# A change to a kernel

A Trainium2 kernel in raw Bass. Each change is traced through the code before it is run; then its result is given, and at the end why.

## The inputs

From the reference program:

~~~python
kernel_name = 'mk_sandwich_d1_jaxref_r8_2d8a92'
~~~

The reference program's inputs, by name, type and shape:

~~~text
L0_attn_x: float32 [2, 1024, 128]
L0_attn_w_in: float32 [384, 128]
L0_attn_kernel_offsets: float32 [16, 16]
L0_attn_kernel_amplitudes: float32 [16, 16]
L0_attn_kernel_sharpness: float32 [16, 16]
L0_ffn_ln1_w: float32 [128]
L0_ffn_ln1_b: float32 [128]
L0_ffn_w_qkv: float32 [128, 384]
L0_ffn_w_proj: float32 [128, 128]
L0_ffn_ln2_w: float32 [128]
L0_ffn_ln2_b: float32 [128]
L0_ffn_gate_w: float32 [128, 8]
L0_ffn_gate_b: float32 [8]
L0_ffn_w1: float32 [8, 128, 512]
L0_ffn_w2: float32 [8, 512, 128]
~~~

## The kernel

This version passes the check below. Parts that the changes do not touch are left out, as marked.

~~~python
import concourse.bass as bass
from concourse import mybir
from contextlib import ExitStack
import numpy as np
def sandwich_kernel(nc, x, w_in, offsets, amplitudes, sharpness, ln1_w, ln1_b, w_qkv, w_proj,
                    ln2_w, ln2_b, gate_w, gate_b, w1, w2, out):
    fp32, bf16 = mybir.dt.float32, mybir.dt.bfloat16
    ALU, ACT, AX = mybir.AluOpType, mybir.ActivationFunctionType, mybir.AxisListType
    B, L, D = x.shape
    P = 128
    T = B * L
    TT = T // P
    H = offsets.shape[0]
    NK = offsets.shape[1]
    DH = D // H
    SCALE = float(np.float32(1.0) / np.sqrt(np.float32(DH)))
    EPS = 1e-5
    E, _, HID = w1.shape
    HC = HID // P
    U = B * H
    QB = L // P
    N = 512
    G = T // N
    TG = N // P
# ... lines 25 to 31 stand in the diff
    SKW = 2 * L - 32
    VM = 32
    NS = (T - E) // P + E
    BODIES = -(-NS // 4)
    LAST = NS - 4 * (BODIES - 1)
    tokens_dram = nc.dram_tensor("tokens", (T, D), fp32, kind="Internal").ap()
# ... lines 38 to 43 stand in the diff
    with ExitStack() as ctx:
        def sb(name, shape, dt=fp32):
            return ctx.enter_context(nc.sbuf_tensor(name, shape, dt))
        def sem(name):
            return ctx.enter_context(nc.semaphore(name))
        x_res = sb("x_res", [P, TT, D])
        y_res = sb("y_res", [P, TT, D])
        norm = sb("norm", [P, TT, D])
        feat = sb("feat", [P, T])
        v_nat = sb("v_nat", [P, TT, D])
        q_rows = sb("q_rows", [P, 2, T], bf16)
        k_rows = sb("k_rows", [P, 2, T], bf16)
        tables = sb("tables", [P, 4096])
        bias_tab = tables[:, 0:2 * TAW].rearrange("p (s c) -> p s c", s=2)
        more_rows = sb("more_rows", [P, 2, 2, T], bf16)
        skew = feat[:, :].bitcast(bf16).rearrange("p (s c) -> p s c", s=2)
        no_use = [y_res[:, n * TG:(n + 1) * TG, :].rearrange("p t d -> p (t d)").bitcast(bf16) for n in range(2)]
# ... lines 61 to 67 stand in the diff
        bias_rest = prob_mem[:, 6144 + N:6144 + 2 * N]
        bias_parts = prob_mem[:, 7168:7168 + 3 * N // 2].bitcast(bf16).rearrange("p (t n) -> p t n", t=3)
        parts = prob_mem[:, 8192:14336].bitcast(bf16).rearrange("p (s t n) -> p s t n", s=2, t=3)
        rest = prob_mem[:, 14336:16384].rearrange("p (r s n) -> p r s n", r=2, s=2)
        WE = 2 * HID
        at = [0]
        def inside(n):
            at[0] += n
            return prob_mem[:, at[0] - n:at[0]]
# ... lines 77 to 84 left out
        o_ring = sb("o_ring", [P, 2, L // 4])
# ... lines 86 to 95 left out
        amp_sel = sb("amp_sel", [P, 2, VM])
        ident = sb("ident", [P, P])
        ident_b = sb("ident_b", [P, P], bf16)
        eps_col = sb("eps_col", [P, 1])
        order = sb("order", [P, E])
        stats = sb("stats", [P, TT, 6])
        meanvar = sb("meanvar", [P, TT, 2])
# ... lines 103 to 109 stand in the diff
        max_parts = sb("max_parts", [P, 2, 3 * QB], bf16)
        max_rows = sb("max_rows", [3 * QB, 2, P], bf16)
        gate = sb("gate", [P, TT, E])
        gate_max = sb("gate_max", [P, TT, 1])
        onehot = sb("onehot", [P, TT + 1, E], bf16)
        before = sb("before", [P, P], bf16)
# ... lines 116 to 140 left out
        expert_u = sb("expert_u", [P, NS], mybir.dt.uint32)
        token_u = sb("token_u", [P, NS], mybir.dt.uint32)
        bank = ctx.enter_context(nc.psum_tensor("bank", [P, 8, N], fp32))
# ... lines 144 to 150 stand in the diff
        bias_loaded = sem("bias_loaded")
        w_in_loaded = sem("w_in_loaded")
        weights_loaded = sem("weights_loaded")
# ... lines 154 to 179 left out
        q_mm = [sem(f"q{a}_mm") for a in range(2)]
        k_mm = [sem(f"k{a}_mm") for a in range(2)]
        v_mm = [sem(f"v{a}_mm") for a in range(2)]
# ... lines 183 to 187 left out
        parts_stored = [sem(f"parts{a}_stored") for a in range(2)]
        first_loaded = [sem(f"first{a}_loaded") for a in range(2)]
        qk_loaded = [[sem(f"qk{a}_loaded{s}") for s in range(4)] for a in range(2)]
# ... lines 191 to 194 left out
        sa_done = [sem(f"sa{a}_done") for a in range(2)]
        max_done = [sem(f"max{a}_done") for a in range(2)]
        sb_done = [sem(f"sb{a}_done") for a in range(2)]
        exp_done = [sem(f"exp{a}_done") for a in range(2)]
# ... lines 199 to 207 stand in the diff
        mrow_stored = [sem(f"mrow{a}_stored") for a in range(2)]
        mrow_loaded = [[sem(f"mrow{a}_loaded{s}") for s in range(2)] for a in range(2)]
        proj_mm = sem("proj_mm")
# ... lines 211 to 235 left out
        past_wait_dve = sem("past_wait_dve")
# ... lines 237 to 242 left out
        def norm_group_out(eng, n, g):
            eng.wait_ge(ln_out_dve, dve_tiles_before(n) + (g + 1) * (TG - ACT_TILES[n]))
            eng.wait_ge(ln_out_act, act_tiles_before(n) + (g + 1) * ACT_TILES[n])
        WARM = 12
        MAX_AT = 2
# ... lines 248 to 250 left out
        def entry(ul, kb, f):
            return ul * EU + 2 * kb + f + (kb > MAX_AT)
        def out_entry(ul):
            return ul * EU + OUT
        def b_bank(n):
            n %= EU * UB
            return SB[n % 3 if n < EU * UB - 1 else 1]
        def bank_user(n):
            m = n - 1
            while b_bank(m) is not b_bank(n):
# ... lines 261 to 277 stand in the diff
        @block.sync
        def _(sp):
            x_tiles = x.rearrange("b (t p) d -> p (b t) d", p=P)
            for g in range(G):
                sp.dma_start(x_res[:, g * TG:(g + 1) * TG, :], x_tiles[:, g * TG:(g + 1) * TG, :]).then_inc(x_loaded[g], 16)
# ... lines 283 to 289 left out
            sp.dma_start(gate_b_sb[:], bass.AP(gate_b.tensor, gate_b.offset, [[0, P], [1, E]])).then_inc(weights_loaded, 16)
            for n, v in enumerate((ln1_w, ln1_b, ln2_w, ln2_b)):
                sp.dma_start(ln_par[:, n:n + 1], v.rearrange("(d o) -> d o", o=1)).then_inc(weights_loaded, 16)
            def store_bias():
                sp.wait_ge(bias_out, 1)
                for c in range(4):
                    sp.dma_start(bias_dram[:, c * N:(c + 1) * N], bias_row[VM * c:VM * c + H, :]).then_inc(bias_stored, 16)
            def store_parts(a, groups):
                for g in groups:
# ... lines 299 to 307 left out
                    if a == 0 and g == 1:
                        sp.wait_ge(bias_stored, 16 * 4)
                        for half in range(2):
                            table_of(sp, 0, 0, half)
                        sp.wait_ge(bias_split, 4)
                        for c in range(4):
                            sp.dma_start(bp_dram[:, :, c * N:(c + 1) * N], bias_parts[VM * c:VM * c + H]).then_inc(bias_parts_stored, 16)
                sp.wait_ge(parts_stored[a], 16 * 4 * (groups[-1] + 1))
            def rows_of(a, h, slot, loaded, which=(0, 1), lo=0, hi=T):
# ... lines 317 to 327 stand in the diff
                store_parts(a, range(G // 2))
                rows_of(a, 0, 0, first_loaded[a], lo=0, hi=L)
                store_parts(a, range(G // 2, G))
                rows_of(a, 0, 0, qk_loaded[a][0], lo=L, hi=T)
# ... lines 332 to 338 left out
            def maxima_of(a, u, ul):
                sp.wait_ge(max_copied[a], u + 1)
                head_slot, b = (ul // B) % 4, ul % B
                sp.dma_start(maxima_dram[ul % 2], max_rows[:, ul % 2, :]).then_inc(mrow_stored[a], 16)
                sp.wait_ge(mrow_stored[a], 16 * (u + 1))
                maxima = maxima_dram[ul % 2].rearrange("(p q) c -> p (q c)", p=3)
# ... lines 345 to 350 stand in the diff
                    for ul in range(UB):
                        u = UB * i + ul
                        hl = ul // B
                        if a == 0 and not (last and hl >= 2):
# ... lines 355 to 362 stand in the diff
                        if first and ul < B:
                            rows_of(a, ul + 2, ul + 2, qk_loaded[a][ul + 2])
                        elif not (last and ul >= B):
                            if ul % B == 0:
                                sp.wait_ge(sb_done[a], 2 * QB * u)
                            rows_of(a, 4 * i + hl + 3, (hl + 3) % 4, qk_loaded[a][(hl + 3) % 4], which=(ul % B,))
                        if a == 1 and first:
                            experts_of(ul)
                body(0, first=True)
# ... lines 372 to 377 stand in the diff
            stage(1)
            token_tiles = tokens_dram.rearrange("(t p) d -> p t d", p=P)
            for g in range(G):
                norm_group_out(sp, 4, g)
                sp.dma_start(token_tiles[:, g * TG:(g + 1) * TG, :], norm[:, g * TG:(g + 1) * TG, :]).then_inc(tokens_stored, 16)
            sp.wait_ge(y_scattered, 16 * NS)
            moe_tiles = moe_dram[0:T].rearrange("(t p) d -> p t d", p=P)
            for g in range(G):
                sp.dma_start(norm[:, g * TG:(g + 1) * TG, :], moe_tiles[:, g * TG:(g + 1) * TG, :]).then_inc(y_loaded[g], 16)
            out_tiles = out.rearrange("b (t p) d -> p (b t) d", p=P)
            for g in range(G):
                sp.wait_ge(out_ready, g + 1)
                sp.dma_start(out_tiles[:, g * TG:(g + 1) * TG, :], norm[:, g * TG:(g + 1) * TG, :]).then_inc(out_stored, 16)
            sp.wait_ge(out_stored, 16 * G)
        @block.gpsimd
        def _(pool):
            steps = [0]
            def chain(ins):
                steps[0] += 1
                ins.then_inc(pool_step, 1)
# ... lines 398 to 401 left out
            chain(nc.gpsimd.affine_select(out=ident[:], in_=ident[:], compare_op=ALU.not_equal, fill=1.0, base=0,
                                          pattern=[[-1, P]], channel_multiplier=1))
            nc.gpsimd.tensor_copy(ident_b[:], ident[:]).then_inc(ident_ready, 1)
            nc.gpsimd.memset(eps_col[:], EPS).then_inc(ident_ready, 1)
            chain(nc.gpsimd.memset(amp_sel[:], 1.0))
            chain(nc.gpsimd.affine_select(out=amp_sel[:], in_=amp_sel[:], compare_op=ALU.is_ge, fill=0.0, base=0,
                                          pattern=[[P, 2], [-NK, VM]], channel_multiplier=1))
            nc.gpsimd.affine_select(out=amp_sel[:], in_=amp_sel[:], compare_op=ALU.is_ge, fill=0.0,
                                    base=NK - 1, pattern=[[-P, 2], [NK, VM]], channel_multiplier=-1).then_inc(mask_ready, 1)
# ... lines 411 to 415 left out
            chain(nc.gpsimd.memset(v_ring[:], 0.0))
            chain(nc.gpsimd.memset(v_ring[:, :, :, DH:DH + 1], 1.0))
            pool.sem_inc(ones_ready, 1)
# ... lines 419 to 425 stand in the diff
            pool.wait_ge(consts_ready, 2)
            chain(nc.gpsimd.memset(onehot[:], 0.0))
            chain(nc.gpsimd.memset(ones_b[:], 1.0))
            chain(nc.gpsimd.affine_select(out=before[:], in_=ones_b[:], compare_op=ALU.is_gt, fill=0.0, base=0,
                                          pattern=[[1, P]], channel_multiplier=-1))
            chain(nc.gpsimd.memset(lower[:], 1.0))
            chain(nc.gpsimd.affine_select(out=lower[:], in_=lower[:], compare_op=ALU.is_gt, fill=0.0, base=0,
                                          pattern=[[1, E], [-1, E]], channel_multiplier=0))
            for dst, pattern, base, per_row in ((tile_start, [[P, NS + 1]], 0, 0), (tile_no, [[1, NS]], 0, 0),
# ... lines 435 to 438 left out
            pool.sem_inc(moe_consts_ready, 1)
            def v_of(a, h, slot, wait):
                if wait:
                    pool.wait_ge(av_done[a], B * (h - 1))
                pool.sem_inc(past_wait_pool, 1)
                nc.gpsimd.tensor_copy(v_ring[:, slot, :, 0:DH],
                                      v_nat[:, :, bass.ds(h * DH, DH)]).then_inc(v_ready[a], 1)
# ... lines 446 to 453 left out
            def split_maxima(a, u, slot):
                pool.wait_ge(max_done[a], QB * (u + 1))
                m, r = unit_max[:, slot, :], max_rest[:, slot]
                hi, mid, lo = (max_parts[:, slot, n * QB:(n + 1) * QB] for n in range(3))
                pool.sem_inc(past_wait_pool, 1)
                nc.gpsimd.tensor_copy(hi, m).then_inc(split_step[a], 1)
                pool.wait_ge(split_step[a], 4 * u + 1)
                nc.gpsimd.tensor_tensor(mid, m, hi, ALU.subtract).then_inc(split_step[a], 1)
# ... lines 462 to 481 left out
            def add_odd_groups(dst, wait, added):
                for g in range(1, G, 2):
                    ts = slice(g * TG, (g + 1) * TG)
# ... lines 485 to 508 left out
        def _(act):
# ... lines 510 to 517 left out
            def projections(a):
                for g in range(G):
# ... lines 520 to 524 left out
                    nc.scalar.copy(parts[:, 1, 0, cols], bank[:, 5 + 2 * (g % 2), :]).then_inc(part_hi[a], 1)
                    act.wait_ge(v_mm[a], g + 1)
                    nc.scalar.copy(v_nat[:, g * TG:(g + 1) * TG, :],
                                   bank[:, g, :].rearrange("p (t d) -> p t d", t=TG)).then_inc(v_evac[a], 1)
                    for s in range(2):
                        act.wait_ge(part_rest[a], 2 * g + s + 1)
                        nc.scalar.copy(parts[:, s, 1, cols], rest[:, g % 2, s, :]).then_inc(part_mid[a], 1)
# ... lines 532 to 536 left out
            norm_part(0, x_res, norm)
            act.wait_ge(w_t_mm, 1)
            nc.scalar.copy(w_in_t[:].rearrange("p c d -> p (c d)"), bank[:, 4, 0:3 * D]).then_inc(w_t_ready, 1)
            act.wait_ge(sharp_ready, 2)
            for t in range(2):
# ... lines 542 to 551 stand in the diff
            for half in range(2):
                table_of(act, 1, 1, half)
# ... lines 554 to 578 stand in the diff
            norm_part(3, y_res, norm)
            projections(1)
            stage(1)
            norm_part(4, y_res, norm)
            for g in range(G // 2):
                act.wait_ge(tp_done, 3 * G + g + 1)
                nc.scalar.activation(feat[:, g * N:(g + 1) * N], bank[:, g, :], ACT.Identity, scale=ln_par[:, 2:3],
# ... lines 586 to 600 left out
        def _(dve):
            dve.wait_ge(bias_loaded, 48)
            nc.vector.tensor_scalar(neg_sharp[:], bias_par[:, 2, :], -1.0, None, ALU.mult).then_inc(sharp_ready, 1)
            dve.wait_ge(sharp_ready, 1)
            nc.vector.tensor_tensor(neg_sharp[:], neg_sharp[:], bias_par[:, 2, :], ALU.min).then_inc(sharp_ready, 1)
            def norm_stats(n, src, before=None):
                for t in range(TT):
                    if before and t % TG == 0:
                        before(t // TG)
                    nc.vector.bn_stats(stats[:, t, :], src[:, t, :]).then_inc(ln_stats, 1)
# ... lines 611 to 613 left out
            def norm_apply(n, src, dst, then=None, then_groups=range(G)):
# ... lines 615 to 619 left out
                for g in range(G):
                    for t in range(g * TG, (g + 1) * TG - ACT_TILES[n]):
                        nc.vector.tensor_scalar(dst[:, t, :], src[:, t, :], meanvar[:, t, 0:1], rstd[:, t:t + 1],
                                                ALU.subtract, ALU.mult).then_inc(ln_out_dve, 1)
# ... lines 624 to 630 left out
            for t in range(2):
                ins = nc.vector.tensor_scalar(amp_sel[:, t, :], amp_sel[:, t, :], bias_par[:, 1, t:t + 1], None, ALU.mult)
            ins.then_inc(amp_ready, 1)
            def feature_major(a, par=None, groups=range(G), banks=G, ready=feat_ready):
                for g in groups:
                    dve.wait_ge(tp_done, a * G + g + 1)
                    dst, src = feat[:, g * N:(g + 1) * N], bank[:, g % banks, :]
                    if par is None:
                        nc.vector.tensor_copy(dst, src).then_inc(ready, 1)
                    else:
                        nc.vector.tensor_scalar(dst, src, ln_par[:, par:par + 1], ln_par[:, par + 1:par + 2],
                                                ALU.mult, ALU.add).then_inc(ready, 1)
            def projections(a):
                for g in range(G):
                    cols = slice(g * N, (g + 1) * N)
                    for s in range(2):
# ... lines 647 to 649 left out
                        nc.vector.scalar_tensor_tensor(rest[:, g % 2, s, :], bank[:, 4 + 2 * (g % 2) + s, :], SCALE if s == 0 else 1.0,
                                                       parts[:, s, 0, cols], ALU.mult, ALU.subtract).then_inc(part_rest[a], 1)
# ... lines 652 to 654 left out
                                                ALU.subtract).then_inc(part_lo[a], 1)
                    if a == 0 and g == 0:
                        dve.wait_ge(bias_mm, 1)
# ... lines 658 to 673 stand in the diff
                if a == 0:
                    dve.sem_inc(past_wait_dve, 1)
                    tab = bias_tab[:, head_slot, qb * P + L - 1:qb * P + L]
                    bias = bass.AP(tab.tensor, tab.offset, [list(tab.ap[0]), [-1, L]])
                    nc.vector.tensor_tensor_reduce(out=no_use[qb % 2], in0=scores, in1=bias, scale=1.0, scalar=LEAST, op0=ALU.add,
# ... lines 679 to 689 stand in the diff
                for qb in range(QB):
# ... lines 691 to 698 stand in the diff
                        done = last and ul >= UB - AU
                        if a == 0 and ul % B == 0 and not done:
                            dve.wait_ge(tab_loaded[hl % 2], 32 * (2 * i + hl // 2 + 1))
# ... lines 702 to 723 stand in the diff
            norm_apply(1, norm, norm, add_x, range(0, G, 2))
            norm_stats(2, x_res, lambda g: dve.wait_ge(x_added[g % 2], g // 2 + 1))
            norm_apply(2, x_res, y_res)
            norm_stats(3, y_res, lambda g: norm_group_out(dve, 2, g))
            norm_apply(3, y_res, norm)
            dve.wait_ge(weights_loaded, 16 * 8)
# ... lines 730 to 739 stand in the diff
                nc.vector.tensor_tensor(y_res[:, ts, :], y_res[:, ts, :],
                                        bank[:, 2 + g, :].rearrange("p (t d) -> p t d", t=TG), ALU.add).then_inc(proj_added, 1)
                dve.wait_ge(proj_added, g + 1)
            norm_stats(4, y_res, add_projection)
            norm_apply(4, y_res, norm)
            feature_major(3, 2, range(G // 2, G), ready=gate_feat_ready)
            n = [0]
            def chain(ins):
                n[0] += 1
                ins.then_inc(gate_step, 1)
# ... lines 750 to 837 left out
            def add_experts(g):
                ts = slice(g * TG, (g + 1) * TG)
# ... lines 840 to 848 left out
        def _(pe):
            pe.wait_ge(ident_ready, 1)
            pe.wait_ge(w_in_loaded, 16)
            for c in range(3):
                ins = nc.tensor.transpose(bank[:, 4, c * D:(c + 1) * D], w_in_nat[:, c, :], ident[:])
# ... lines 854 to 857 left out
            def transposes(a, src, wait):
                for g in range(G):
                    wait(g)
                    for tt in range(TG):
                        ins = nc.tensor.transpose(bank[:, g, tt * P:(tt + 1) * P], src[:, g * TG + tt, :], ident[:])
                    ins.then_inc(tp_done, 1)
            def bias_rows():
# ... lines 865 to 867 left out
                for t in range(2):
                    for c in range(4):
                        ins = nc.tensor.matmul(bank[VM * c:VM * (c + 1), 3, :], amp_sel[:, t, :],
                                               bias_e[:, t, c * N:(c + 1) * N],
                                               start=(t == 0), stop=(t == 1), tile_position=(0, VM * c))
                ins.then_inc(bias_mm, 1)
            def projections(a, wq, wk, wv):
                for g in range(G):
# ... lines 876 to 879 left out
                    nc.tensor.matmul(bank[:, 4 + 2 * (g % 2), :], wq, feat[:, cols], start=True, stop=True).then_inc(q_mm[a], 1)
                    if g >= 2:
                        pe.wait_ge(part_rest[a], 2 * g - 2)
                    nc.tensor.matmul(bank[:, 5 + 2 * (g % 2), :], wk, feat[:, cols], start=True, stop=True).then_inc(k_mm[a], 1)
                    if a == 0 and g == G - 1:
                        pe.wait_ge(bias_out, 1)
                    for tt in range(TG):
                        t = g * TG + tt
                        ins = nc.tensor.matmul(bank[:, g, tt * P:(tt + 1) * P], feat[:, t * P:(t + 1) * P], wv,
                                               start=True, stop=True)
                    ins.then_inc(v_mm[a], 1)
                    if a == 0 and g == 1:
                        bias_rows()
# ... lines 893 to 903 stand in the diff
                                        k_ring[head_slot][rows, b * L + f * N:b * L + (f + 1) * N], start=True, stop=True)
            def weigh_v(a, ul, kb, last_inc):
                head_slot, b = (ul // B) % 2, ul % B
# ... lines 907 to 913 stand in the diff
            def before_av(a, i, ul, guard_bank):
                u = 4 * i + ul
                if ul % 2 == 0:
                    pe.wait_ge(v_ready[a], 2 * i + ul // 2 + 1)
                if guard_bank:
                    pe.wait_ge(o_ready[a], u)
            pe.wait_ge(part_rest[0], 2 * G)
            pe.wait_ge(v_evac[0], G)
            def block_a(a, u, ul, qb, guard, halves=(0, 1)):
                if guard:
                    pe.wait_ge(max_done[a], QB * u + qb - 1)
                for f in halves:
                    ins = scores_a(qb % 2, (ul // B) % 4, ul % B, qb, f)
                return ins
            def maxima_t(a, u, slot, dst):
                pe.wait_ge(split_step[a], 4 * u + 4)
                nc.tensor.transpose(dst, max_parts[:, slot, :], ident_b[:]).then_inc(max_t_mm[a], 1)
            def b_bank_free(a, i, n, first, last):
                ul, half = bank_user(n)
                if first and ul < 0:
                    return
# ... lines 935 to 945 stand in the diff
                return nc.tensor.matmul(b_bank(entry(ul, kb, f)), k_ring[ul // B][rows, b * L + kb * P:b * L + (kb + 1) * P],
                                        q_ring[ul // B][rows, b * L + f * N:b * L + (f + 1) * N],
                                        start=True, stop=(a == 1))
            def bias_b(ul, kb, f):
                for c in range(4):
                    at = f * N - kb * P - 32 * c + L - 32
                    ins = nc.tensor.matmul(b_bank(entry(ul, kb, f))[32 * c:32 * (c + 1), :], flip[:], skew[0:96, (ul // B) % 2, at:at + N],
                                           start=False, stop=True, tile_position=(0, 32 * c))
                ins.then_inc(sb_done[0], 1)
            def stage(a):
                for qb in range(QB):
                    if qb == 0:
                        pe.wait_ge(first_loaded[a], 16 * QK_DMAS)
                    block_a(a, 0, 0, qb, qb >= 2).then_inc(sa_done[a], 1)
                pe.wait_ge(qk_loaded[a][0], 16 * QK_DMAS)
                for qb in range(QB):
                    block_a(a, 1, 1, qb, True).then_inc(sa_done[a], 1)
                    if qb == MAX_AT:
                        maxima_t(a, 0, 0, max_t(2))
                if a == 0:
                    pe.wait_ge(flip_ready, 1)
                def body(i, first=False, last=False):
# ... lines 968 to 974 stand in the diff
                        for kb in range(QB):
                            if kb == 0 and lu % B == 0 and not done:
                                pe.wait_ge(qk_loaded[a][(lu // B) % 4], 16 * QK_DMAS * (i + 1 + lu // UB))
                            for f in range(2):
                                b_bank_free(a, i, entry(ul, kb, f), first, last)
                                ins = scores_b(a, ul, kb, f)
                                if a == 1:
                                    ins.then_inc(sb_done[1], 1)
                                if not done:
# ... lines 984 to 997 stand in the diff
                            if kb < 2:
# ... lines 999 to 1020 stand in the diff
            pe.wait_ge(weights_loaded, 16 * 8)
            projections(1, w_qkv_sb[:, 0, :], w_qkv_sb[:, 1, :], w_qkv_sb[:, 2, :])
# ... lines 1023 to 1025 left out
            def output_transposes(groups):
                for g in groups:
                    for tt in range(TG):
                        ins = nc.tensor.transpose(bank[:, g % 2, tt * P:(tt + 1) * P], norm[:, g * TG + tt, :], ident[:])
                    ins.then_inc(tp_done, 1)
            def output_projection(groups):
                for g in groups:
                    pe.wait_ge(feat_ready, 2 * G + g + 1)
                    for tt in range(TG):
                        t = g * TG + tt
# ... lines 1036 to 1049 stand in the diff
            keep_warm(WARM)
            transposes(3, norm, lambda g: norm_group_out(pe, 4, g))
            pe.wait_ge(proj_added, G)
            for t in range(TT):
                g = t // TG
# ... lines 1055 to 1058 left out
                ins = nc.tensor.matmul(bank[:, 7, t * E:(t + 1) * E], feat[:, t * P:(t + 1) * P], gate_w_sb[:], start=True, stop=True)
            ins.then_inc(gate_mm, 1)
# ... lines 1061 to 1063 left out
            for t in range(TT):
                ins = nc.tensor.matmul(out_tiles_e[:, (t + 1) * E:], ones_b[:], spread_ap(onehot[:, t, :], [0, TT - t], [1, E]),
                                       start=False, stop=(t == TT - 1))
            ins.then_inc(rank_mm, 1)
            pe.wait_ge(numbers_ready, 3)
            for t in range(TT):
                ins = nc.tensor.matmul(bank[:, 7, 0:2 * NS], has_place[:, t, :], numbers[:, t].rearrange("p a j -> p (a j)"),
                                       start=(t == 0), stop=(t == TT - 1))
            ins.then_inc(numbers_mm, 1)
            def sorted_rows(i, n):
# ... lines 1074 to 1077 left out
                nc.tensor.transpose(bank[:, n % 2, 0:P], slot_rows[:, n, :], ident[:]).then_inc(slot_t_mm, 1)
            def up(i, n, first):
# ... lines 1080 to 1084 left out
                for c in range(HC):
                    ins = nc.tensor.matmul(bank[:, 2 + n % 2, c * P:(c + 1) * P], w_ring[:, n, c * P:(c + 1) * P],
                                           slot_feat[:, n, :], start=True, stop=True)
                ins.then_inc(up_mm, 1)
            def down(i, n, first):
# ... lines 1090 to 1093 left out
                for c in range(HC):
                    ins = nc.tensor.matmul(bank[:, 4 + n % 2, 0:D], hidden[:, n % 2, c, :],
# ... lines 1096 to 1131 left out
~~~

## The check

Each version is built for the chip and then run in the instruction-level simulator with its race detector on. The run must end, and the outputs must be finite and agree with the reference within bounds. A version can fail by a data race, a semaphore race, a deadlock, NaN or inf, wrong values, a read of memory that it has not written, or a refusal by the build. The simulator fills memory that was never written with NaN and refuses most reads of bytes that still belong to an earlier tile. The race detector takes semaphore waits and drains, with what follows from them, as order. Queue order serves between TensorE's matmuls and transposes, except in the row-tile case below; on another engine it does not order a compute instruction's write after an earlier compute instruction's read, whatever the distance. It also counts as data races, when nothing orders them, two engines on one PSUM bank and 32-partition quadrant, reads included; two matmuls from different row tiles of one tiling mode into one bank and quadrant; and two Pool instructions in which different Q7 cores both read or both write the same 16 partitions, the cores being counted from each operand's start partition. A wait on an engine's compute instruction covers its earlier compute instructions. Most reads of SBUF or PSUM bytes last written under another tensor's name are refused, padding included.

## Change 1, to the kernel above

~~~diff
--- before.py
+++ after.py
@@ -25,7 +25,8 @@
     LEAST = -3.0e38
     PAIRS = H // 2
     KR = 7 * DH
-    QK_DMAS = 8
+    QK_DMAS = 10
+    SUM_LOADS = 5 + 2 * 4
     HP = P // 2
     UB = 8
     TAW = 2 * L - P
@@ -38,6 +39,7 @@
     moe_dram = nc.dram_tensor("moe_out", (T + NS * P, D), fp32, kind="Internal").ap()
     qp_dram = [nc.dram_tensor(f"q_parts{a}", (H, DH, 3, T), bf16, kind="Internal").ap() for a in range(2)]
     kp_dram = [nc.dram_tensor(f"k_parts{a}", (H, 3, DH, T), bf16, kind="Internal").ap() for a in range(2)]
+    o_dram = nc.dram_tensor("unit_sums", (U, P, L // 4), fp32, kind="Internal").ap()
     maxima_dram = nc.dram_tensor("maxima_rows", (2, 3 * QB, P), bf16, kind="Internal").ap()
     bias_dram = nc.dram_tensor("bias_rows", (H, 2 * L), fp32, kind="Internal").ap()
     bp_dram = nc.dram_tensor("bias_parts", (H, 3, 2 * L), bf16, kind="Internal").ap()
@@ -61,7 +63,9 @@
         q_ring = [q_rows[:, 0], q_rows[:, 1], more_rows[:, 0, 0], more_rows[:, 0, 1]]
         k_ring = [k_rows[:, 0], k_rows[:, 1], more_rows[:, 1, 0], more_rows[:, 1, 1]]
         prob_mem = sb("prob_mem", [P, 2 * QB * L])
-        prob = prob_mem[:, :].rearrange("p (s k q) -> p s k q", s=2, k=QB)
+        prob = prob_mem[:, 0:QB * L].rearrange("p (k q) -> p k q", k=QB)
+        o_all = prob_mem[:, QB * L:QB * L + T]
+        den_all = prob_mem[0:H, QB * L + T:QB * L + 2 * T]
         bias_e = prob_mem[:, 0:4096].rearrange("p (t n) -> p t n", t=2)
         rel_pos = prob_mem[:, 4096:6144]
         bias_row = prob_mem[:, 6144:6144 + N]
@@ -103,7 +107,7 @@
         std = sb("std", [P, TT])
         rstd = sb("rstd", [P, TT])
         shift_by = sb("shift_by", [P, TT])
-        recip = sb("recip", [P, 2, 4, 2])
+        recip = sb("recip", [P, 2, TG, H])
         flip = sb("flip", [96, 32], bf16)
         unit_max = sb("unit_max", [P, 2, QB])
         max_rest = sb("max_rest", [P, 2, QB])
@@ -144,7 +148,6 @@
         SA = [bank[:, 0:2, :], bank[:, 2:4, :]]
         SB = [bank[:, 4 + n, :] for n in range(3)]
         AV = bank[:, 7, 0:L // 4]
-        LAST_OUT = bank[:, 4, 0:2 * P]
         def spread_ap(ap, *dims):
             return bass.AP(ap.tensor, ap.offset, [list(ap.ap[0])] + [list(d) for d in dims])
         x_loaded = [sem(f"x_loaded{g}") for g in range(G)]
@@ -199,9 +202,11 @@
         v_ready = [sem(f"v{a}_ready") for a in range(2)]
         av_done = [sem(f"av{a}_done") for a in range(2)]
         o_ready = [sem(f"o{a}_ready") for a in range(2)]
-        unit_t_mm = [sem(f"unit{a}_t_mm") for a in range(2)]
-        unit_recip = [sem(f"unit{a}_recip") for a in range(2)]
-        unit_scaled = [sem(f"unit{a}_scaled") for a in range(2)]
+        o_stored = [[sem(f"o{a}_stored{s}") for s in range(2)] for a in range(2)]
+        o_loaded = [[sem(f"o{a}_loaded{b}") for b in range(2)] for a in range(2)]
+        natural_mm = [sem(f"natural{a}_mm") for a in range(2)]
+        natural_recip = [sem(f"natural{a}_recip") for a in range(2)]
+        natural_done = [sem(f"natural{a}_done") for a in range(2)]
         split_step = [sem(f"split{a}_step") for a in range(2)]
         max_t_mm = [sem(f"max{a}_t_mm") for a in range(2)]
         max_copied = [sem(f"max{a}_copied") for a in range(2)]
@@ -261,17 +266,15 @@
                 m -= 1
             ul, r = m // EU, m % EU
             return ul, (None if r == OUT else r - (r > OUT))
-        def out_of(n):
-            return b_bank(n)[:, 0:2 * P]
         def max_t(n):
-            return b_bank(n)[0:3 * QB, 2 * P:2 * P + P // 2].bitcast(bf16)
+            return b_bank(n)[0:3 * QB, 0:P // 2].bitcast(bf16)
         def table_of(queue, h, slot, half):
             row = bias_dram[bass.ds(h, 1), half * HP:half * HP + TAW]
             src = bass.AP(row.tensor, row.offset, [[1, HP], [1, TAW]])
             queue.dma_start(bias_tab[half * HP:(half + 1) * HP, slot, :], src).then_inc(tab_loaded[slot], 16)
         def skew_of(queue, h, slot):
             row = bp_dram[bass.ds(h, 1), 0, 0:SKW]
-            src = bass.AP(row.tensor, row.offset, [[2 * L, 3], [1, 32], [1, SKW]])
+            src = bass.AP(row.tensor, row.offset, [[1, 32], [2 * L, 3], [1, SKW]])
             queue.dma_start(skew[0:96, slot, 0:SKW], src).then_inc(skew_loaded[slot], 16)
         ctx.enter_context(nc.allow_non_contiguous_dma(reason="head rows and skewed tables"))
         block = ctx.enter_context(nc.Block())
@@ -317,11 +320,15 @@
                 for s in which:
                     ring = (q_ring, k_ring)[s][slot]
                     one = (qp_dram, kp_dram)[s][a][bass.ds(h, 1), 0, 0, lo:hi]
-                    pairs = ([[0, 2], [T, 3 * DH]], [[T, 2 * DH], [0, 3]])[s]
                     last = (qp_dram[a][bass.ds(h, 1), :, 0, lo:hi], kp_dram[a][bass.ds(h, 1), 2, :, lo:hi])[s]
                     for f in range(2):
-                        sp.dma_start(ring[f * HP:f * HP + 6 * DH, lo:hi],
-                                     bass.AP(one.tensor, one.offset, pairs + [[1, hi - lo]])).then_inc(loaded, 16)
+                        if s == 0:
+                            for r in range(2):
+                                sp.dma_start(ring[f * HP + 3 * DH * r:f * HP + 3 * DH * (r + 1), lo:hi],
+                                             bass.AP(one.tensor, one.offset, [[T, 3 * DH], [1, hi - lo]])).then_inc(loaded, 16)
+                        else:
+                            sp.dma_start(ring[f * HP:f * HP + 6 * DH, lo:hi],
+                                         bass.AP(one.tensor, one.offset, [[T, 2 * DH], [0, 3], [1, hi - lo]])).then_inc(loaded, 16)
                         sp.dma_start(ring[f * HP + 6 * DH:f * HP + KR, lo:hi],
                                      last.rearrange("o d n -> (o d) n")).then_inc(loaded, 16)
             def first_rows(a):
@@ -345,6 +352,24 @@
                 for f in range(2):
                     sp.dma_start(q_ring[head_slot][f * HP + KR:f * HP + KR + 3, b * L + f * N:b * L + (f + 1) * N],
                                  maxima[:, f * N:(f + 1) * N]).then_inc(mrow_loaded[a][ul % 2], 16)
+            def store_sums(a, u, slot):
+                sp.wait_ge(o_ready[a], u + 1)
+                sp.dma_start(o_dram[bass.ds(u, 1)].rearrange("o p w -> (o p) w"), o_ring[:, slot, :]).then_inc(o_stored[a][slot], 16)
+            def load_sums(a, b, first, heads):
+                sp.wait_ge(o_stored[a][b], 16 * (first + heads + (heads > 1)))
+                W = L // 4
+                unit = o_dram[B * first + b]
+                if heads == 1:
+                    sp.dma_start(o_all[first * DH:(first + 1) * DH, b * L:(b + 1) * L],
+                                 bass.AP(unit.tensor, unit.offset, [[W, DH], [VM * W, 4], [1, W]])).then_inc(o_loaded[a][b], 16)
+                else:
+                    for c in range(4):
+                        sp.dma_start(o_all[first * DH:(first + heads) * DH, b * L + c * W:b * L + (c + 1) * W],
+                                     bass.AP(unit.tensor, unit.offset + VM * W * c,
+                                             [[B * P * W, heads], [W, DH], [1, W]])).then_inc(o_loaded[a][b], 16)
+                sp.dma_start(den_all[first:first + heads, b * L:(b + 1) * L],
+                             bass.AP(unit.tensor, unit.offset + DH * W,
+                                     [[B * P * W, heads], [VM * W, 4], [1, W]])).then_inc(o_loaded[a][b], 16)
             def stage(a):
                 maxima_of(a, 0, 0)
                 def body(i, first=False, last=False):
@@ -355,8 +380,14 @@
                             if ul % B == 0:
                                 sp.wait_ge(max_done[0], QB * (u + B))
                             table_of(sp, 4 * i + hl + 2, hl % 2, ul % B)
+                        if not (first and ul == 0):
+                            store_sums(a, u - 1, (ul - 1) % B)
                         if not (last and ul == UB - 1):
                             maxima_of(a, u + 1, ul + 1)
+                        if last and ul in (2, 3):
+                            load_sums(a, ul - 2, 0, H - UB // B)
+                        if last and ul >= 2:
+                            load_sums(a, ul % B, (u - 2) // B, 1)
                         if a == 0 and ul % B == 0 and not (first and ul == 0) and not (last and hl == 3):
                             sp.wait_ge(sb_done[0], 2 * QB * u)
                             skew_of(sp, 4 * i + hl + 1, (hl + 1) % 2)
@@ -372,6 +403,9 @@
                 with sp.Fori(1, U // UB - 1) as i:
                     body(i)
                 body(U // UB - 1, last=True)
+                load_sums(a, 0, H - 1, 1)
+                store_sums(a, U - 1, 1)
+                load_sums(a, 1, H - 1, 1)
             stage(0)
             first_rows(1)
             rows_of(1, 1, 1, qk_loaded[1][1])
@@ -419,7 +453,7 @@
             chain(nc.gpsimd.memset(flip[:], 0.0))
             for n in range(3):
                 chain(nc.gpsimd.affine_select(out=flip[:], in_=flip[:], compare_op=ALU.not_equal, fill=1.0,
-                                              base=-31 - 32 * n, pattern=[[1, 32]], channel_multiplier=1))
+                                              base=-93 - n, pattern=[[3, 32]], channel_multiplier=1))
             pool.sem_inc(flip_ready, 1)
             nc.gpsimd.iota(order[:], [[-1, E]], base=E, channel_multiplier=0,
                            allow_small_or_imprecise_dtypes=True).then_inc(consts_ready, 1)
@@ -542,10 +576,10 @@
                 act.wait_ge(bias_sq, t + 1)
                 nc.scalar.activation(bias_e[:, t, :], bias_e[:, t, :], ACT.Exp,
                                      scale=neg_sharp[:, t:t + 1]).then_inc(bias_exp, 1)
-            def evacuate(a, u, slot, wait):
+            def evacuate(a, u, slot, stored):
                 act.wait_ge(av_done[a], u + 1)
-                if wait:
-                    act.wait_ge(unit_t_mm[a], u - 1)
+                if stored is not None:
+                    act.wait_ge(o_stored[a][slot], stored)
                 nc.scalar.copy(o_ring[:, slot, :], AV).then_inc(o_ready[a], 1)
             projections(0)
             act.wait_ge(bias_stored, 16 * 4)
@@ -554,25 +588,31 @@
             act.wait_ge(bias_parts_stored, 16 * 4)
             for h in range(2):
                 skew_of(act, h, h)
+            def maxima_out(a, u, slot, src, stored):
+                act.wait_ge(max_t_mm[a], u + 1)
+                if stored:
+                    act.wait_ge(mrow_stored[a], 16 * (u - 1))
+                nc.scalar.copy(max_rows[:, slot, :], src).then_inc(max_copied[a], 1)
             def stage(a):
+                maxima_out(a, 0, 0, max_t(2), False)
                 def body(i, first=False, last=False):
                     for ul in range(UB):
                         u = UB * i + ul
-                        if not (first and ul < 2):
-                            act.wait_ge(av_done[a], u - 1)
                         for kb in range(QB):
                             if kb == 2 and not (first and ul < 1):
-                                evacuate(a, u - 1, (ul - 1) % 2, not (first and ul < 3))
+                                evacuate(a, u - 1, (ul - 1) % 2, None if first and ul < 3 else 16 * (4 * i + (ul - 1) // 2))
                             for half in range(2):
                                 act.wait_ge(sb_done[a], 2 * (QB * u + kb) + half + 1)
-                                nc.scalar.activation(prob[:, ul % 2, kb, half * N:(half + 1) * N],
+                                nc.scalar.activation(prob[:, kb, half * N:(half + 1) * N],
                                                      b_bank(entry(ul, kb, half)),
                                                      ACT.Exp).then_inc(exp_done[a], 1)
+                            if kb == MAX_AT and not (last and ul == UB - 1):
+                                maxima_out(a, u + 1, (ul + 1) % 2, max_t(out_entry(ul)), not (first and ul == 0))
                 body(0, first=True)
                 with act.Fori(1, U // UB - 1) as i:
                     body(i)
                 body(U // UB - 1, last=True)
-                evacuate(a, U - 1, (U - 1) % 2, True)
+                evacuate(a, U - 1, (U - 1) % 2, 16 * (H - 1))
             stage(0)
             norm_part(1, norm, norm)
             norm_part(2, x_res, y_res)
@@ -658,16 +698,15 @@
                         nc.vector.tensor_copy(bias_row, bank[:, 3, :]).then_inc(bias_out, 1)
             feature_major(0)
             projections(0)
-            def scale_unit(a, u, h, b, slot, out):
-                out_t = out.rearrange("p (s c m) -> p c s m", s=2, c=4)
-                dve.wait_ge(unit_t_mm[a], u + 1)
-                dve.sem_inc(past_wait_dve, 1)
-                nc.vector.reciprocal(recip[:, slot], out_t[:, :, :, DH]).then_inc(unit_recip[a], 1)
-                dve.wait_ge(unit_recip[a], u + 1)
-                dve.sem_inc(past_wait_dve, 1)
-                nc.vector.tensor_tensor(norm[:, b * QB:(b + 1) * QB, bass.ds(h * DH, DH)].rearrange("p (c s) j -> p c s j", s=2),
-                                        out_t[:, :, :, 0:DH], spread_ap(recip[:, slot], [2, 4], [1, 2], [0, DH]),
-                                        ALU.mult).then_inc(unit_scaled[a], 1)
+            def natural(a, g):
+                ts = slice(g * TG, (g + 1) * TG)
+                dve.wait_ge(natural_mm[a], g + 1)
+                nc.vector.reciprocal(recip[:, g % 2], bank[:, 4 + g % 2, 0:TG * H].rearrange("p (t h) -> p t h", t=TG)
+                                     ).then_inc(natural_recip[a], 1)
+                dve.wait_ge(natural_recip[a], g + 1)
+                nc.vector.tensor_tensor(norm[:, ts, :].rearrange("p t (h d) -> p (t h) d", h=H),
+                                        bank[:, g % 2, :].rearrange("p (t h d) -> p (t h) d", t=TG, h=H),
+                                        spread_ap(recip[:, g % 2], [1, TG * H], [0, DH]), ALU.mult).then_inc(natural_done[a], 1)
             def block_max(a, u, qb, slot, head_slot):
                 dve.wait_ge(sa_done[a], QB * u + qb + 1)
                 scores = SA[qb % 2].rearrange("p a n -> p (a n)")
@@ -679,11 +718,6 @@
                                                    op1=ALU.max, accum_out=unit_max[:, slot, qb:qb + 1]).then_inc(max_done[0], 1)
                 else:
                     nc.vector.tensor_reduce(unit_max[:, slot, qb:qb + 1], scores, AX.X, ALU.max).then_inc(max_done[1], 1)
-            def maxima_out(a, u, slot, src, stored):
-                dve.wait_ge(max_t_mm[a], u + 1)
-                if stored:
-                    dve.wait_ge(mrow_stored[a], 16 * (u - 1))
-                nc.vector.tensor_copy(max_rows[:, slot, :], src).then_inc(max_copied[a], 1)
             def stage(a):
                 if a == 0:
                     dve.wait_ge(tab_loaded[0], 32)
@@ -691,8 +725,6 @@
                     block_max(a, 0, qb, 0, 0)
                 for qb in range(QB):
                     block_max(a, 1, qb, 1, 0)
-                    if qb == MAX_AT:
-                        maxima_out(a, 0, 0, max_t(2), False)
                 def body(i, first=False, last=False):
                     for ul in range(UB):
                         u, hl = UB * i + ul, (ul + AU) // B
@@ -702,22 +734,14 @@
                         for qb in range(QB):
                             if not done:
                                 block_max(a, u + AU, qb, ul % 2, hl % 2)
-                            if qb == MAX_AT:
-                                if not (last and ul == UB - 1):
-                                    maxima_out(a, u + 1, (ul + 1) % 2, max_t(out_entry(ul)), not (first and ul == 0))
-                                if not (first and ul < 2):
-                                    scale_unit(a, u - 2, 4 * i + (ul - 2) // 2, ul % 2, ul % 2, out_of(out_entry(ul)))
-                    if last:
-                        scale_unit(a, U - 2, H - 1, 0, 0, SA[0][:, 0, 0:2 * P])
                 body(0, first=True)
                 with dve.Fori(1, U // UB - 1) as i:
                     body(i)
                 body(U // UB - 1, last=True)
             stage(0)
             def last_units(g):
-                if g == G // 2:
-                    scale_unit(0, U - 1, H - 1, 1, 1, LAST_OUT)
-                dve.wait_ge(unit_scaled[0], U - 1 if g < G // 2 else U)
+                natural(0, g)
+                dve.wait_ge(natural_done[0], g + 1)
             norm_stats(1, norm, last_units)
             def add_x(g, ts):
                 nc.vector.tensor_tensor(x_res[:, ts, :], x_res[:, ts, :], norm[:, ts, :], ALU.add).then_inc(x_added[0], 1)
@@ -730,10 +754,13 @@
             feature_major(1, 0)
             projections(1)
             stage(1)
+            for g in range(G // 2):
+                natural(1, g)
             feature_major(2, None, range(G // 2), 2)
             def add_projection(g):
                 if g == G // 2:
-                    scale_unit(1, U - 1, H - 1, 1, 1, LAST_OUT)
+                    for late in range(G // 2, G):
+                        natural(1, late)
                     feature_major(2, None, range(G // 2, G), 2)
                 ts = slice(g * TG, (g + 1) * TG)
                 dve.wait_ge(proj_mm, g + 1)
@@ -893,11 +920,17 @@
             transposes(0, norm, lambda g: norm_group_out(pe, 0, g))
             pe.wait_ge(w_t_ready, 1)
             projections(0, w_in_t[:, 2, :], w_in_t[:, 0, :], w_in_t[:, 1, :])
-            def to_natural(a, u, slot, out):
-                pe.wait_ge(o_ready[a], u + 1)
-                for half in range(2):
-                    ins = nc.tensor.transpose(out[:, half * P:(half + 1) * P], o_ring[:, slot, half * P:(half + 1) * P], ident[:])
-                ins.then_inc(unit_t_mm[a], 1)
+            def to_natural(a, g):
+                pe.wait_ge(o_loaded[a][g // (G // B)], 16 * SUM_LOADS)
+                if g >= 2:
+                    pe.wait_ge(natural_done[a], g - 1)
+                for tt in range(TG):
+                    t = g * TG + tt
+                    nc.tensor.transpose(bank[:, 4 + g % 2, tt * H:(tt + 1) * H], den_all[:, t * P:(t + 1) * P], ident[0:H, 0:H])
+                for tt in range(TG):
+                    t = g * TG + tt
+                    ins = nc.tensor.transpose(bank[:, g % 2, tt * P:(tt + 1) * P], o_all[:, t * P:(t + 1) * P], ident[:])
+                ins.then_inc(natural_mm[a], 1)
             def scores_a(slot, head_slot, b, qb, f):
                 rows = slice(f * HP, f * HP + KR)
                 return nc.tensor.matmul(SA[slot][:, f, :], q_ring[head_slot][rows, b * L + qb * P:b * L + (qb + 1) * P],
@@ -907,7 +940,7 @@
                 W = L // 4
                 for c in range(4):
                     ins = nc.tensor.matmul(AV[VM * c:VM * (c + 1), :], v_ring[:, head_slot, b * QB + kb, :],
-                                           prob[:, ul % 2, kb, c * W:(c + 1) * W], start=(kb == 0), stop=(kb == QB - 1),
+                                           prob[:, kb, c * W:(c + 1) * W], start=(kb == 0), stop=(kb == QB - 1),
                                            tile_position=(0, VM * c))
                 if last_inc:
                     ins.then_inc(av_done[a], 1)
@@ -935,11 +968,8 @@
                 u = UB * i + ul
                 if half is not None:
                     pe.wait_ge(exp_done[a], 2 * QB * u + half + 1)
-                else:
-                    if not (last and ul == UB - 1):
-                        pe.wait_ge(max_copied[a], u + 2)
-                    if not (first and ul < 2):
-                        pe.wait_ge(unit_scaled[a], u - 1)
+                elif not (last and ul == UB - 1):
+                    pe.wait_ge(max_copied[a], u + 2)
             def scores_b(a, ul, kb, f):
                 rows = slice(f * HP, f * HP + KR + 3)
                 b = ul % B
@@ -968,7 +998,7 @@
                     for ul in range(UB):
                         u, lu = UB * i + ul, ul + AU
                         done = last and lu >= UB
-                        no_max, no_out = last and ul == UB - 1, first and ul < 2
+                        no_max = last and ul == UB - 1
                         pe.wait_ge(mrow_loaded[a][ul % 2], 32 * (4 * i + ul // 2 + 1))
                         if a == 0 and ul % B == 0:
                             pe.wait_ge(skew_loaded[(ul // B) % 2], 16 * (2 * i + ul // (2 * B) + 1))
@@ -984,14 +1014,6 @@
                                     ins = block_a(a, u + AU, lu, kb, f == 0, (1 - f,))
                             if not done:
                                 ins.then_inc(sa_done[a], 1)
-                            if kb == MAX_AT:
-                                b_bank_free(a, i, out_entry(ul), first, last)
-                                if not no_out:
-                                    to_natural(a, u - 2, ul % 2, out_of(out_entry(ul)))
-                                if not no_max:
-                                    maxima_t(a, u + 1, (ul + 1) % 2, max_t(out_entry(ul)))
-                            if last and ul == UB - 1 and kb == QB - 2:
-                                to_natural(a, u - 1, (ul - 1) % 2, SA[0][:, 0, 0:2 * P])
                             if a == 0:
                                 for f in range(2):
                                     bias_b(ul, kb, f)
@@ -999,22 +1021,27 @@
                                 if not (first and ul == 0):
                                     pe.wait_ge(exp_done[a], 2 * (QB * (u - 1) + kb + 6) + 2)
                                     weigh_v(a, (ul - 1) % UB, kb + 6, kb == 1)
-                            elif kb > 2:
-                                if kb == 3:
+                            else:
+                                if kb == 2:
                                     before_av(a, UB // 4 * i, ul, not (first and ul == 0))
                                 pe.wait_ge(exp_done[a], 2 * (QB * u + kb - 2) + 2)
-                                for late in range(0 if kb == 3 else kb - 2, kb - 1):
-                                    weigh_v(a, ul, late, False)
+                                weigh_v(a, ul, kb - 2, False)
+                            if kb == MAX_AT and not no_max:
+                                b_bank_free(a, i, out_entry(ul), first, last)
+                                maxima_t(a, u + 1, (ul + 1) % 2, max_t(out_entry(ul)))
                 body(0, first=True)
                 with pe.Fori(1, U // UB - 1) as i:
                     body(i)
                 body(U // UB - 1, last=True)
             stage(0)
             pe.wait_ge(exp_done[0], 2 * QB * U)
+            for g in range(G // 2):
+                to_natural(0, g)
             for kb in (6, 7):
                 weigh_v(0, 3, kb, kb == 7)
-            to_natural(0, U - 1, 1, LAST_OUT)
-            pe.wait_ge(unit_scaled[0], U)
+            for g in range(G // 2, G):
+                to_natural(0, g)
+            pe.wait_ge(natural_done[0], G)
             norm_group_out(pe, 2, G - 1)
             keep_warm(WARM)
             transposes(1, norm, lambda g: norm_group_out(pe, 3, g))
@@ -1036,14 +1063,17 @@
                         ins = nc.tensor.matmul(bank[:, 2 + g, tt * P:(tt + 1) * P], feat[:, t * P:(t + 1) * P], w_proj_sb[:],
                                                start=True, stop=True)
                     ins.then_inc(proj_mm, 1)
-            pe.wait_ge(unit_scaled[1], U - 1)
-            output_transposes(range(G // 2))
             pe.wait_ge(exp_done[1], 2 * QB * U)
+            for g in range(G // 2):
+                to_natural(1, g)
             for kb in (6, 7):
                 weigh_v(1, 3, kb, kb == 7)
+            pe.wait_ge(natural_done[1], G // 2)
+            output_transposes(range(G // 2))
             output_projection(range(G // 2))
-            to_natural(1, U - 1, 1, LAST_OUT)
-            pe.wait_ge(unit_scaled[1], U)
+            for g in range(G // 2, G):
+                to_natural(1, g)
+            pe.wait_ge(natural_done[1], G)
             output_transposes(range(G // 2, G))
             output_projection(range(G // 2, G))
             pe.wait_ge(ln_stats, 5 * TT)
~~~

### Trace

1. Hunks in order.
- Constants: `QK_DMAS` 8 to 10, `SUM_LOADS = 5 + 2 * 4`.
- New DRAM `o_dram` (U, P, L // 4).
- `prob` shrinks to one slot, `prob_mem[:, 0:8192]`; `o_all` takes 8192:10240 and `den_all` 10240:12288 on H partitions. `recip` becomes [P, 2, TG, H]; `LAST_OUT` and `out_of` go.
- Semaphores `unit_*` go; `o_stored`, `o_loaded`, `natural_*` come. `max_t` moves to columns 0:64 of its bank.
- `skew_of` and `flip` reorder the 96 rows; `rows_of` splits the q DMA.
- SP: `store_sums`, `load_sums`. ACT: `maxima_out` moves in, `evacuate` waits on `o_stored`, the `av_done` wait goes.
- DVE: `natural` replaces `scale_unit`. PE: new `to_natural`, `maxima_t` later, `weigh_v` of kb 0 one kb earlier, new tails.

2. Sizes. `f` covers L in two N = 512 halves, so L = 1024, QB = 8. The printed indexing gives B = 2, D = 128, T = 2048, TT = 16, G = 4, U = 32. `SUM_LOADS` and row indices fit H = 16, DH = 8. `recip` grows by 448 bytes per partition, which is small.

3. Do the q/k counts agree? q issues 2 × (2 + 1) = 6, k issues 2 × 2 = 4, total 10 = `QK_DMAS`. A later head sends q on even `ul` and k on odd, again 10. The rows f*64 + 0..23, 24..47, 48..55 equal the old pattern. Closed.

4. Do skew and flip still match? The source dims [32][3] put shift j, part t on partition 3j + t. `affine_select` fills where p + 3c − 93 − n = 0, that is p = 3(31 − c) + n: shift 31 − c, part n, for n = 0..2. Previously p = 32n + 31 − c gave the same shift. Same sum, top row 95. Closed.

5. One `prob` slot: can ACT overwrite `prob[:, kb]` before PE has read it for the previous unit? For kb ≤ 5, `weigh_v(a, ul, kb - 2, False)` of unit u−1 was issued at its kb + 2, before unit u's `scores_b`. ACT waits `sb_done`, which that later PE work increments. For kb 6 and 7 the reads stand at kb 0 and 1 of unit u, and ACT writes them only after the `sb_done` of kb 6 and 7. A wait on an engine's compute instruction covers its earlier compute instructions. The removed `av_done` wait is not needed.

6. AV, bank 7. At kb = 2, `before_av` waits `o_ready >= u`. ACT evacuates u−1 at its kb 2, after `av_done >= u`, which PE raises at kb 1. Neither waits forward. Each 32-row quadrant starts with kb = 0, so the bit clearing is per quadrant, as the Trainium skill's PSUM page describes.

7. `o_ring` reuse. Unit 2 is evacuated at ul = 3 of the first body with stored = 16 × 1. In a middle body, i = 1, ul = 0: unit 7, slot 1, 16 × (4 − 1) = 48, which is units 1, 3, 5. The last, unit 31, waits 240 = 15 stores. A slot's next store is issued only after ACT passed that wait, so no two increments share a count. Stage 1's unguarded first copies follow stage 0 through `o_loaded`, PE, DVE and the norm.

8. Loads. In the last body ul = 2 (u = 26), SP loads 12 heads for b = 0 after 16 × 13; the thirteenth store, unit 24, was issued at ul = 1. At ul = 3, b = 1 waits 208 and unit 25 was stored at ul = 2. Singles are head 12 at ul 2/3, 13 at 4/5, 14 at 6/7, 15 in the tail. Per b: 5 + 4 × 2 = 13 DMAs, equal to `SUM_LOADS`. The wait is for the full total, as the skill's DMA page requires.

9. Addresses. The single form reads d at step W and chunk c at VM*W, into 1024 columns; `DH * W` is the ones row. The group form steps B*P*W per head. Row h*8 + d and column b*1024 + c*256 + w follow. `den_all` receives 16 heads × 2048 columns, all written.

10. Does `o_all` overlap a live use? It covers part of `parts` (8192:14336). SP waited `parts_stored` for the stage, and DVE's reads precede that through the projections. Stage 1's `parts` writes follow PE's `q_mm[1]`, after its `to_natural(0, …)`. The `inside` layout is left out, so later MoE uses cannot be checked in full.

11. `maxima_out` on ACT. PE issues `maxima_t(u+1)` at kb 2, after waiting exp (u, 0) and entry 3's exp. ACT copies after its kb 2 exps, so it blocks neither. SP waits `max_copied` after `store_sums(u-1)`, whose evacuation ACT did earlier in the same kb. The `mrow_stored >= 16*u` wait covers the old slot, because SP awaits each store in turn. Initially `max_t(2)` and entry 2 share a bank; PE waits `mrow_loaded` first.

12. DVE lost its `max_t_mm` wait. Does `unit_max[:, ul % 2]` get overwritten while Pool still splits unit u? `block_max(u+2)` waits `sa_done`, incremented in PE's unit u, after PE waited `split_step >= 4*u + 4` for `maxima_t(u)`. Closed.

13. In the last unit `no_max` skips the OUT wait, and entry 9 (kb 4, f 0) has no wait either. Its bank was last used by entry 3 (kb 1, f 1). At kb 3, `weigh_v` of kb 1 waits both exps of kb 1. Closed.

14. `to_natural` operands. The [16, 128] fp32 input with `ident[0:H, 0:H]` gives [128, 16] at bank 4 + g%2; four 128-column transposes fill bank g%2. Banks 4–6 were released by `exp_done = 2*QB*U`. Banks 0–3 were read by DVE before the splits that PE awaited. K = 16 and K = 128 tiles go to different banks.

15. `natural`: `reciprocal` reads PSUM and writes SBUF; the multiply has one PSUM input and one SBUF input, [P, 64, 8] each. `recip[:, g % 2]` is rewritten at g + 2, after `natural_mm >= g + 3`, which PE raises after waiting `natural_done >= g + 1`. The read before it is ordered, in both stages.

16. Tails. Groups 0, 1 need only `o_loaded[a][0]`, all issued before `store_sums(a, U - 1, 1)`. PE then does the two `weigh_v`, ACT evacuates unit 31, SP loads b = 1, and groups 2, 3 proceed. In stage 1, DVE does natural 0, 1, then `feature_major`, then `add_projection`; PE's groups 2, 3 follow `feat_ready`, so banks 0 and 1 are free. Projection groups 2, 3 write banks 4, 5 after `natural_done >= G`. No cycle.

17. Semaphores rise by eight; the total cannot be formed, lists being left out. No printed line still names a removed symbol.

18. Forecast: no failure found. The riskiest access is ACT's overwrite of the single `prob` slot, closed by the wait on `sb_done`, which PE raises after the reading `weigh_v`. Residual doubt lies in the unseen `inside` layout and the semaphore total.

Verdict before the run: it passes the check (chance of passing: 85 in 100).

### Result

The version passed the check. It also gave the right result on a Trainium2 chip.

## Why change 1 passed

A near version failed with a semaphore race:

~~~text
SemaphoreRace: Activation (I-2392) waits for semaphore $181 o0_stored >= 16, which can be met by SP (I-162) (incremented it to 16) and also by SP (I-181) (incremented it to 32): on hardware the wait may pass after either.
~~~

From that version to this one:

~~~diff
--- before.py
+++ after.py
@@ -203,5 +203,5 @@
         av_done = [sem(f"av{a}_done") for a in range(2)]
         o_ready = [sem(f"o{a}_ready") for a in range(2)]
-        o_stored = [sem(f"o{a}_stored") for a in range(2)]
+        o_stored = [[sem(f"o{a}_stored{s}") for s in range(2)] for a in range(2)]
         o_loaded = [[sem(f"o{a}_loaded{b}") for b in range(2)] for a in range(2)]
         natural_mm = [sem(f"natural{a}_mm") for a in range(2)]
@@ -355,7 +355,7 @@
             def store_sums(a, u, slot):
                 sp.wait_ge(o_ready[a], u + 1)
-                sp.dma_start(o_dram[bass.ds(u, 1)].rearrange("o p w -> (o p) w"), o_ring[:, slot, :]).then_inc(o_stored[a], 16)
+                sp.dma_start(o_dram[bass.ds(u, 1)].rearrange("o p w -> (o p) w"), o_ring[:, slot, :]).then_inc(o_stored[a][slot], 16)
             def load_sums(a, b, first, heads):
-                sp.wait_ge(o_stored[a], 16 * (B * (first + heads - 1) + b + 1))
+                sp.wait_ge(o_stored[a][b], 16 * (first + heads + (heads > 1)))
                 W = L // 4
                 unit = o_dram[B * first + b]
@@ -577,8 +577,8 @@
                 nc.scalar.activation(bias_e[:, t, :], bias_e[:, t, :], ACT.Exp,
                                      scale=neg_sharp[:, t:t + 1]).then_inc(bias_exp, 1)
-            def evacuate(a, u, slot, wait):
+            def evacuate(a, u, slot, stored):
                 act.wait_ge(av_done[a], u + 1)
-                if wait:
-                    act.wait_ge(o_stored[a], 16 * (u - 1))
+                if stored is not None:
+                    act.wait_ge(o_stored[a][slot], stored)
                 nc.scalar.copy(o_ring[:, slot, :], AV).then_inc(o_ready[a], 1)
             projections(0)
@@ -601,5 +601,5 @@
                         for kb in range(QB):
                             if kb == 2 and not (first and ul < 1):
-                                evacuate(a, u - 1, (ul - 1) % 2, not (first and ul < 3))
+                                evacuate(a, u - 1, (ul - 1) % 2, None if first and ul < 3 else 16 * (4 * i + (ul - 1) // 2))
                             for half in range(2):
                                 act.wait_ge(sb_done[a], 2 * (QB * u + kb) + half + 1)
@@ -613,5 +613,5 @@
                     body(i)
                 body(U // UB - 1, last=True)
-                evacuate(a, U - 1, (U - 1) % 2, True)
+                evacuate(a, U - 1, (U - 1) % 2, 16 * (H - 1))
             stage(0)
             norm_part(1, norm, norm)
~~~

The easiest place to break was the completion count of the `o_dram` stores. Before unit u reuses an `o_ring` slot, ACT must know that the store of unit u−2 has landed, while the store of unit u−1 may still be in flight.

In the near version all stores of a stage shared `o_stored[a]`, and `evacuate` waited for `16 * (u - 1)`. For unit 2 that is 16. The message says that two SP instructions increment `o0_stored`, one to 16 and one to 32, and that the wait "may pass after either"; these are likely the stores of units 0 and 1, which SP issues without awaiting the first. The Trainium skill's DMA page gives the ground: a DMA's 16 increments come from engines that finish independently, so a later DMA's increments can fill an earlier one's count, and each in-flight slot needs its own semaphore.

Here `.then_inc(o_stored[a][slot], 16)` gives each slot its own count. Unit 2 waits for 16 on slot 0, which only unit 0 has raised. The next store on that slot is unit 2's own; it needs ACT's `o_ready` increment for unit 2, which comes after that wait, so no later increment can meet the earlier wait. `load_sums` waits on `o_stored[a][b]` with matching counts: 208 for the first twelve heads, when thirteen stores of that slot have been issued.

The trace in hindsight. The forecast was right. Step 7 decided it: "A slot's next store is issued only after ACT passed that wait, so no two increments share a count"; step 8 carried the same count into the loads.

Step 14's release of banks 4–6 by `exp_done` also covers the `max_t` that these banks can hold, because ACT's last `maxima_out` precedes its last exps.

The result settles the doubts of steps 10, 17 and 18 about the left-out `inside` layout and the semaphore total. Those rested on left-out lines.

To carry over. When a change adds DMAs that can be in flight together, check that each in-flight slot that is waited for on its own has its own semaphore, and that, for every wait on the earlier count, the next DMA on that semaphore is issued only after that wait has passed or after the increments that it counts have arrived.
